# A change to a kernel

A Trainium2 kernel in raw Bass. Each change is traced through the code before it is run; then its result is given, and at the end why.

## The inputs

From the reference program:

~~~python
kernel_name = 'mk_decoder_postln_d1_seqx_r4_f9fe51'
~~~

The reference program's inputs, by name, type and shape:

~~~text
x: float32 [32, 100, 256]
ctx_1024: float32 [32, 361, 256]
mask_1xSxS2_ik1: int32 [1, 100, 361]
L0_attn_W_q: float32 [256, 256]
L0_attn_W_k: float32 [256, 256]
L0_attn_W_v: float32 [256, 256]
L0_attn_W_o: float32 [256, 256]
L0_attn_W_down_kv: float32 [256, 64]
L0_attn_W_up_k: float32 [64, 256]
L0_attn_W_up_v: float32 [64, 256]
L0_xattn_Wq: float32 [64, 256]
L0_xattn_bq: float32 [64]
L0_xattn_Wk: float32 [64, 256]
L0_xattn_bk: float32 [64]
L0_xattn_Wv: float32 [64, 256]
L0_xattn_bv: float32 [64]
L0_xattn_Wo: float32 [256, 64]
L0_xattn_bo: float32 [256]
L0_ffn_Wg: float32 [256, 16]
L0_ffn_bg: float32 [16]
L0_ffn_W1: float32 [16, 256, 1024]
L0_ffn_b1: float32 [16, 1024]
L0_ffn_W2: float32 [16, 1024, 256]
L0_ffn_b2: float32 [16, 256]
~~~

## The kernel

This version passes the check below. Parts that the changes do not touch are left out, as marked.

~~~python
from contextlib import ExitStack
import numpy as np
import concourse.bass as bass
from concourse import mybir
F32 = mybir.dt.float32
I32 = mybir.dt.int32
U32 = mybir.dt.uint32
ALU = mybir.AluOpType
ACT = mybir.ActivationFunctionType
AX_X = mybir.AxisListType.X
P = 128
B, S, D = 32, 100, 256
DC = D // P
H, HD = 16, 16
HQ = 4
HP = P // HD
Q = H // HQ
STRIP = P // HQ
DL = 64
M = 361
MT = [(0, 128), (128, 128), (256, 105)]
DK = 64
E, HID = 16, 1024
HC = HID // P
T = B * S
CAP = -(-T // E)
HALF = CAP // 2
ROW = 260
GATE, TOK = D, D + 1
FAR = 1.0e6
MASKED = -1.0e30
EPS = 1e-5
LOOP0, LOOP1 = 4, 14
STEPS = 20
C_ID, C_DEC, C_TRI, C_HM, C_REV, C_TOK = 0, 128, 228, 328, 336, 368
C_ALL = 400
def constants():
    c = np.zeros((P, C_ALL), np.float32)
    i = np.arange(S)
    c[:, C_ID:C_ID + P] = np.eye(P)
    t = i.astype(np.float32)
    c[:S, C_DEC:C_DEC + S] = np.exp(np.float32(-0.01) * np.abs(t[:, None] - t[None, :])) / np.float32(16.0)
    c[:S, C_TRI:C_TRI + S] = i[:, None] <= i[None, :]
    c[:, C_HM:C_HM + HP] = np.arange(P)[:, None] // HD == np.arange(HP)[None, :]
    c[:, C_REV:C_REV + 2 * E] = np.tile(E - np.arange(E), 2)[None, :]
    c[:S, C_TOK:C_TOK + B] = i[:, None] + S * np.arange(B)[None, :]
    return c
def decoder_kernel(nc, a, out):
    ctx = ExitStack()
    with ctx:
        def sb(name, shape, dt=F32):
            return ctx.enter_context(nc.sbuf_tensor(name, shape, dt))
        def sem(name):
            return ctx.enter_context(nc.semaphore(name))
        bank = [ctx.enter_context(nc.psum_tensor(f"bank{i}", [P, 512], F32)) for i in range(8)]
        psS, psT, psO, M0, M1, M2 = bank[0:2], bank[2:4], bank[4], bank[5], bank[6], bank[7]
# ... lines 57 to 60 left out
        tri = cst[0:S, C_TRI:C_TRI + S]
        hm = cst[:, C_HM:C_HM + HP]
        rev = cst[0:S, C_REV:C_REV + 2 * E].rearrange("p (s e) -> p s e", s=2)
        tok = cst[0:S, C_TOK:C_TOK + B]
        ones = sb("ones", [P, P])
# ... lines 66 to 116 left out
        x2 = sb("x2", [S, 2, D])
# ... lines 118 to 121 left out
        row = sb("row", [S, 2, ROW])
        lmax = sb("lmax", [S, 2])
        ld = sb("ld", [S, 2, E])
        le = sb("le", [S, 2, E])
        key = sb("key", [S, 2, E])
        kmax = sb("kmax", [S, 2])
        oh = sb("oh", [S, 2, E])
        seen = sb("seen", [S, E])
        pose = sb("pose", [S, 2, E])
        pos = sb("pos", [S, 2])
        over = sb("over", [S, 2])
        base = sb("base", [S, 2])
        slot = sb("slot", [S, 2], I32)
        den = sb("den", [S, 2])
# ... lines 136 to 148 left out
        slots = nc.dram_tensor("slots", [E * CAP, ROW], F32, kind="Internal").ap()
# ... lines 150 to 157 left out
        s_x1T, s_qh, s_kv, s_vh, s_B, s_BT, s_o, s_wo2, s_x2T, s_lg, s_cum = map(
            sem, "s_x1T s_qh s_kv s_vh s_B s_BT s_o s_wo2 s_x2T s_lg s_cum".split())
        s_bT, s_h, s_y = map(sem, "s_bT s_h s_y".split())
        e_q, e_v, e_exp, e_PT, e_x1T, e_qh, e_kv, e_vh, e_BT, e_B, e_o, e_x2T, e_le, e_row = map(
            sem, "e_q e_v e_exp e_PT e_x1T e_qh e_kv e_vh e_BT e_B e_o e_x2T e_le e_row".split())
        e_bT, e_h = map(sem, "e_bT e_h".split())
        d_msk, d_wc, d_lat, d_k, d_mul, d_max, d_rec, d_aT, d_z1, d_st1, d_mv1 = map(
            sem, "d_msk d_wc d_lat d_k d_mul d_max d_rec d_aT d_z1 d_st1 d_mv1".split())
        d_B, d_nm, d_rv, d_z2, d_st2, d_mv2, d_lg, d_st3, d_mv3 = map(
            sem, "d_B d_nm d_rv d_z2 d_st2 d_mv2 d_lg d_st3 d_mv3".split())
        d_lmax, d_ld, d_key, d_kmax, d_oh, d_pose, d_pos, d_base, d_slot, d_seen, d_den, d_row = map(
            sem, "d_lmax d_ld d_key d_kmax d_oh d_pose d_pos d_base d_slot d_seen d_den d_row".split())
# ... lines 170 to 175 left out
        o_row = [sem(f"o_row{i}") for i in range(2)]
        o_yo = [[sem(f"o_yo{i}{j}") for j in range(2)] for i in range(2)]
        class Step:
            def __init__(self, u, s):
                self.u, self.s = u, s
                self.peeled = isinstance(u, int)
            def live(self, k):
                return not self.peeled or 0 <= 2 * self.u + self.s - k < B
            def at(self, per, k, j):
                return self.u * (2 * per) + (per * (self.s - k) + j)
            def half_at(self, k):
                return self.u * 16 + (((self.s - k) // 2) + 1) * 16
            def par(self, k):
                return (self.s - k) % 2
            def pair_live(self, k):
                return not self.peeled or 0 <= self.u - k < B // 2
            def pair(self, k, per=1, j=1):
                return self.u * per + (j - k * per)
            def batch(self, k):
                return self.u * 2 + (self.s - k)
        def experts(eng, expert):
            for r in range(2):
                expert(0, r, r == 1, False, False)
            with eng.Fori(1, E // 2 - 1) as v:
                for r in range(2):
                    expert(v, r, True, True, False)
            for r in range(2):
                expert(E // 2 - 1, r, True, True, r == 1)
        def turns(eng, step):
            for u in range(LOOP0):
                for s in range(2):
                    step(Step(u, s))
            with eng.Fori(LOOP0, LOOP1) as u:
                for s in range(2):
                    step(Step(u, s))
            for u in range(LOOP1, STEPS):
                for s in range(2):
                    step(Step(u, s))
        N_W = 19
        N_SET = 11
        def waits(eng, *pairs):
            values = [v if isinstance(v, int) else eng.to_reg(v) for _, v in pairs]
            eng.wait_ge(l_w, 16)
            for (s_, _), v in zip(pairs, values):
                eng.wait_ge(s_, v)
# ... lines 221 to 226 left out
            def load_xT(t0):
                sp.dma_start(xT[:, :, :], xT_v[:, :, bass.ds(t0, 2 * S)]).then_inc(l_xT, 16)
            def load_xN(b, i):
                sp.dma_start(xN[:, i, :], a["x"][bass.ds(b, 1), :, :].rearrange("o s d -> (o s) d")).then_inc(l_xN[i], 16)
            def load_cT(b, i):
                sp.dma_start(cT[:, i, :, :], ctx_v[:, :, bass.ds(b, 1), :].rearrange("p c o m -> p c (o m)")).then_inc(l_cT[i], 16)
            def load_w1(e, r):
                sp.dma_start(w1[:, r, :, :], a["w1"][bass.ds(e, 1), :, :].rearrange("o (c p) h -> p (o c) h", p=P)).then_inc(l_w1[r], 16)
            def load_w2(e, r):
                sp.dma_start(w2[:, r, :, :], a["w2"][bass.ds(e, 1), :, :].rearrange("o (c p) h -> p (o c) h", p=P)).then_inc(l_w2[r], 16)
            def load_b1(e, r):
                sp.dma_start(b1[:, r, :], a["b1"][bass.ds(e, 1), :, :].rearrange("o p j -> p (o j)")).then_inc(l_w1[r], 16)
            def load_b2(e, r):
                sp.dma_start(b2[:, r, :], a["b2"][bass.ds(e, 1), :].broadcast_to([HALF, D])).then_inc(l_w2[r], 16)
            def load_bx(e, r):
                sp.dma_start(bx[:, r, :, :], slots[bass.ds(e * CAP, CAP), :].rearrange("(i p) c -> p i c", p=HALF)).then_inc(l_bx[r], 16)
            n = [0]
            def w(dst, src):
                sp.dma_start(dst, src).then_inc(l_w, 16)
                n[0] += 1
# ... lines 247 to 317 left out
        def _(pe):
            mm = pe.matmul
            def wait_latest(*users):
                for there, s_, value in users:
                    if there:
                        pe.wait_ge(s_, value)
                        return
# ... lines 325 to 333 left out
            def project_latent(p):
                pe.wait_ge(l_xT, p * 16)
                for c in range(DC):
                    i = mm(M1[0:DL, 0:2 * S], wc[:, c, :], xT[:, c, :], start=c == 0, stop=c == DC - 1)
                i.then_inc(s_lat, 1)
            def project_q():
                for o in range(DC):
                    for c in range(DC):
                        i = mm(M2[:, o * 2 * S:(o + 1) * 2 * S], wq[:, c, o * P:(o + 1) * P], xT[:, c, :],
                               start=c == 0, stop=c == DC - 1)
                i.then_inc(s_q, 1)
            def project_k(p):
                pe.wait_ge(d_lat, p)
                for o in range(DC):
                    i = mm(M0[:, o * 2 * S:(o + 1) * 2 * S], wuk[:, o * P:(o + 1) * P], latT[:, :], start=True, stop=True)
                i.then_inc(s_k, 1)
            project_latent(1)
            project_q()
            project_k(1)
            def project_v(st, bank_):
                mm(bank_[0:S, 0:D], latT[:, st.s * S:(st.s + 1) * S], wuv[:, :], start=True, stop=True).then_inc(s_v, 1)
            def slot0(st):
                s = st.s
                if st.live(5):
                    pe.wait_ge(e_o, st.at(1, 5, 1))
                    wait_latest((s == 0 and st.pair_live(0), e_q, st.pair(0)), (st.live(5), e_BT, st.at(1, 5, 1)))
                    mm(M2[0:S, 0:D], oT[:, :], xwo[:, :], start=True, stop=True).then_inc(s_wo2, 1)
                if st.live(3):
                    pe.wait_ge(l_cT[st.par(3)], st.half_at(3))
                    wait_latest((st.live(5), e_o, st.at(1, 5, 1)), (s == 0 and st.pair_live(0), d_lat, st.pair(0)),
                                (st.live(1), e_v, st.at(1, 1, 1)))
                    for c in range(DC):
                        i = mm(M1[:, 0:M], xwkv[:, c, :], cT[:, st.par(3), c, :], start=c == 0, stop=c == DC - 1)
                    i.then_inc(s_kv, 1)
                if s == 0 and st.pair_live(4):
                    pe.wait_ge(d_oh, st.pair(4))
                    wait_latest((st.pair_live(0), d_k, st.pair(0, 2, 2)), (st.live(4), d_B, st.at(1, 4, 1)),
                                (st.live(5), d_B, st.at(1, 5, 1)), (st.pair_live(5), d_pose, st.pair(5)))
                    mm(M0[0:S, 0:2 * E], tri, oh[:, :, :], start=True, stop=False)
                    mm(M0[0:S, 0:2 * E], ones[0:S, 0:S],
                       seen[:, :].rearrange("p (o e) -> p o e", o=1).broadcast_to([S, 2, E]), start=False, stop=False)
                    mm(M0[0:S, E:2 * E], ones[0:S, 0:S], oh[:, 0, :], start=False, stop=True).then_inc(s_cum, 1)
                if s == 1 and st.live(0):
                    wait_latest((st.live(4), d_B, st.at(1, 4, 1)), (st.live(3), d_z1, st.at(1, 3, 1)),
                                (st.live(0), d_k, st.pair(0, 2, 2)))
                    project_v(st, M0)
            def slot1(st):
                s = st.s
                if st.live(2):
                    pe.wait_ge(d_aT, st.at(1, 2, 1))
                    wait_latest((s == 0 and st.pair_live(4), d_pose, st.pair(4)), (s == 1 and st.live(0), e_v, st.at(1, 0, 1)),
                                (s == 0 and st.pair_live(0), d_k, st.pair(0, 2, 2)),
                                (st.live(4), d_B, st.at(1, 4, 1)), (st.live(3), d_z1, st.at(1, 3, 1)))
                    for c in range(DC):
                        i = mm(M0[0:S, 0:D], aT[:, c, :], wo[:, c, :], start=c == 0, stop=c == DC - 1)
                    i.then_inc(s_wo, 1)
                if st.live(6):
                    pe.wait_ge(p_x2, st.at(1, 6, 1))
                    wait_latest((st.live(5), d_z2, st.at(1, 5, 1)), (st.live(7), d_lg, st.at(1, 7, 1)))
                    for c in range(DC):
                        i = pe.transpose(M2[:, c * S:(c + 1) * S], x2[:, st.par(6), c * P:(c + 1) * P], ident[0:S, 0:S])
                    i.then_inc(s_x2T, 1)
                if st.live(3):
                    pe.wait_ge(p_x1, st.at(1, 3, 1))
                    pe.wait_ge(e_kv, st.at(1, 3, 1))
                    for c in range(DC):
                        i = pe.transpose(M1[:, c * S:(c + 1) * S], x1[:, st.par(3), c * P:(c + 1) * P], ident[0:S, 0:S])
                    i.then_inc(s_x1T, 1)
            def slot2(st):
                s = st.s
                if st.live(3):
                    pe.wait_ge(e_x1T, st.at(1, 3, 1))
                    for m, (m0, mn) in enumerate(MT):
                        i = pe.transpose(M1[0:mn, m * DK:(m + 1) * DK], kvT[DK:2 * DK, m0:m0 + mn],
                                         ident[DK:2 * DK, DK:2 * DK])
                    i.then_inc(s_vh, 1)
                    wait_latest((st.live(2), d_z1, st.at(1, 2, 1)), (s == 0 and st.pair_live(4), d_pose, st.pair(4)))
                    for c in range(DC):
                        i = mm(M0[0:DK, 0:S], xwq[:, c, :], x1T[:, c, :], start=c == 0, stop=c == DC - 1)
                    i.then_inc(s_qh, 1)
                if st.live(6):
                    pe.wait_ge(e_x2T, st.at(1, 6, 1))
                    for c in range(DC):
                        i = mm(M2[0:S, 0:E], x2T[:, c, :], wg[:, c, :], start=c == 0, stop=c == DC - 1)
                    i.then_inc(s_lg, 1)
            def slot3(st):
                s = st.s
                if s == 1 and st.pair_live(-1):
                    wait_latest((st.live(3), e_vh, st.at(1, 3, 1)), (st.live(1), e_v, st.at(1, 1, 1)))
                    project_latent(st.pair(-1))
                if s == 0 and st.live(0):
                    wait_latest((st.live(3), e_vh, st.at(1, 3, 1)), (True, d_lat, st.pair(0)))
                    project_v(st, M1)
                if st.live(4):
                    pe.wait_ge(e_B, st.at(1, 4, 1))
                    wait_latest((st.live(6), d_lg, st.at(1, 6, 1)), (st.live(5), d_z2, st.at(1, 5, 1)),
                                (st.pair_live(0), e_q, st.pair(0)))
                    for m, (m0, mn) in enumerate(MT):
                        i = pe.transpose(M2[0:mn, m * S:(m + 1) * S], pB[:, m0:m0 + mn], ident[0:S, 0:S])
                    i.then_inc(s_BT, 1)
                if st.live(3):
                    pe.wait_ge(e_qh, st.at(1, 3, 1))
                    mm(M0[0:S, 0:M], qhT[:, :], kvT[0:DK, :], start=True, stop=True).then_inc(s_B, 1)
            def ends(st):
                s = st.s
# ... lines 439 to 444 left out
                if st.live(4):
                    wait_latest((s == 1 and st.pair_live(-1), d_lat, st.pair(-1)), (s == 0 and st.live(0), e_v, st.at(1, 0, 1)),
                                (st.live(3), e_vh, st.at(1, 3, 1)), (st.live(5), e_o, st.at(1, 5, 1)))
                    for m, (m0, mn) in enumerate(MT):
# ... lines 449 to 495 left out
            def rows_in(r, loaded):
                pe.wait_ge(l_bx[r], loaded)
                for c in range(DC):
                    for i in range(2):
                        k = c * 2 + i
                        ins = pe.transpose(psX[:, k * HALF:(k + 1) * HALF], bx[:, r, i, c * P:(c + 1) * P], ident[0:HALF, 0:HALF])
                ins.then_inc(s_bT, 1)
# ... lines 503 to 529 left out
        def _(act):
            def copy(dst, src):
                return act.activation(dst, src, ACT.Copy)
            def put_q(p):
                act.wait_ge(s_q, p)
                copy(qT[:, :, :].rearrange("p c t -> p (c t)"), M2[:, 0:DC * 2 * S]).then_inc(e_q, 1)
            def put_v(st, bank_):
                act.wait_ge(s_v, st.at(1, 0, 1))
                for k in range(2):
                    i = copy(vS[:, st.s, :, :].rearrange("p (c k j) w -> p c k j w", c=DC, k=2)[:, :, k, :, k * HD:(k + 1) * HD],
                             bank_[0:S, 0:D].rearrange("p (c k j d) -> p c k j d", c=DC, k=2, j=HQ)[:, :, k, :, :])
                i.then_inc(e_v, 1)
            def probabilities(st, k, g):
                act.wait_ge(p_sub, st.at(Q, k, g + 1))
                if st.live(k + 1):
                    act.wait_ge(s_PT, st.at(Q, k + 1, g + 1))
                act.activation(pr[:, g * HQ:(g + 1) * HQ, :], sc[:, g * HQ:(g + 1) * HQ, :], ACT.Exp).then_inc(e_exp, 1)
            put_q(1)
            def step(st):
                s = st.s
                for g in range(Q):
                    if st.live(1):
                        act.wait_ge(s_PT, st.at(Q, 1, g + 1))
                        if g >= 2 or st.live(2):
                            act.wait_ge(s_PV, st.at(Q, 1, g - 1))
                        copy(pT[:, g % 2, :, :].rearrange("p h q -> p (h q)"), psT[g % 2][0:S, 0:HQ * S]).then_inc(e_PT, 1)
                    if g == 0:
                        if st.live(3):
                            act.wait_ge(s_kv, st.at(1, 3, 1))
                            if st.live(4):
                                act.wait_ge(s_B, st.at(1, 4, 1))
                            act.activation(kvT[:, :], M1[:, 0:M], ACT.Identity, bias=xbkv[:, :]).then_inc(e_kv, 1)
                        if s == 1 and st.live(0):
                            put_v(st, M0)
                        if st.live(1):
                            probabilities(st, 1, Q - 1)
                    if g == 1:
                        if st.live(6):
                            act.wait_ge(s_x2T, st.at(1, 6, 1))
                            copy(x2T[:, :, :].rearrange("p c q -> p (c q)"), M2[:, 0:DC * S]).then_inc(e_x2T, 1)
                        if st.live(3):
                            act.wait_ge(s_x1T, st.at(1, 3, 1))
                            copy(x1T[:, :, :].rearrange("p c q -> p (c q)"), M1[:, 0:DC * S]).then_inc(e_x1T, 1)
                    if g == 2:
                        if st.live(3):
                            act.wait_ge(s_vh, st.at(1, 3, 1))
                            copy(vh[:, st.par(3), 0:2, 0:DK], M1[:, 0:2 * DK].rearrange("p (m d) -> p m d", m=2))
                            copy(vh[0:MT[2][1], st.par(3), 2, 0:DK], M1[0:MT[2][1], 2 * DK:3 * DK]).then_inc(e_vh, 1)
                            act.wait_ge(s_qh, st.at(1, 3, 1))
                            act.activation(qhT[:, :], M0[0:DK, 0:S], ACT.Identity, bias=xbq[:, :]).then_inc(e_qh, 1)
                    if g == 3:
                        if s == 0 and st.live(0):
                            put_v(st, M1)
                        if st.live(4):
                            act.wait_ge(s_BT, st.at(1, 4, 1))
                            copy(pBT[:, 0:2, :].rearrange("p m q -> p (m q)"), M2[:, 0:2 * S])
                            copy(pBT[0:MT[2][1], 2, :], M2[0:MT[2][1], 2 * S:3 * S]).then_inc(e_BT, 1)
                    if g >= 1 and st.live(0):
                        probabilities(st, 0, g - 1)
                if s == 1 and st.pair_live(-1):
                    put_q(st.pair(-1))
                if st.live(3):
# ... lines 592 to 594 left out
                    act.activation(pB[:, :], sB[:, :], ACT.Exp, bias=nmB[:, :], scale=0.125,
                                   accum_out=rsB[:, st.par(3):st.par(3) + 1]).then_inc(e_B, 1)
                if st.live(4):
                    act.wait_ge(s_o, st.at(1, 4, 1))
                    copy(oT[:, :], M1[0:DK + 1, 0:S]).then_inc(e_o, 1)
                if st.live(6):
                    if st.live(8):
                        act.wait_ge(o_row[s], st.half_at(8))
                    copy(row[:, s, 0:D], x2[:, s, :]).then_inc(e_row, 1)
                if s == 1 and st.pair_live(3):
                    act.wait_ge(d_ld, st.pair(3))
                    act.activation(le[:, :, :], ld[:, :, :], ACT.Exp).then_inc(e_le, 1)
            turns(act, step)
            def rows_in(n, r):
                act.wait_ge(s_bT, n)
                copy(bxT[:, r, :, :].rearrange("p c t -> p (c t)"), psX[:, 0:DC * CAP]).then_inc(e_bT, 1)
            rows_in(1, 0)
            def expert(v, r, old1, old2, last):
                act.wait_ge(l_w1[r], v * 32 + 32)
                if old2:
                    act.wait_ge(s_y, v * 2 + (r - 1))
                for q in (0, 2):
                    act.wait_ge(s_h, v * 8 + (4 * r + q + 1))
                    for j in (2 * q, 2 * q + 1):
                        i = act.activation(hT[:, r, j, :], psH[q][:, (j % 2) * CAP:(j % 2 + 1) * CAP], ACT.Relu,
                                           bias=b1[:, r, j:j + 1])
                    i.then_inc(e_h, 1)
                if not last:
                    rows_in(v * 2 + (r + 2), 1 - r)
            experts(act, expert)
        @block.vector
        def _(dve):
            def normal_stats(z, stats, moments, s_z, n_z, s_st, s_mv, value):
                dve.wait_ge(s_z, n_z)
                dve.bn_stats(stats, z).then_inc(s_st, 1)
                waits(dve, (s_st, value))
                dve.bn_aggr(moments, stats).then_inc(s_mv, 1)
# ... lines 632 to 635 left out
            def put_latent(p):
                dve.wait_ge(s_lat, p)
                dve.tensor_copy(latT[:, :], M1[0:DL, 0:2 * S]).then_inc(d_lat, 1)
            def put_keys(p):
                dve.wait_ge(s_k, p)
                for i in range(2):
                    src = M0[:, 0:DC * 2 * S].rearrange("p (c o t) -> p c o t", c=DC, o=1)[:, :, :, i * S:(i + 1) * S]
                    dve.tensor_tensor(kM[:, i, :, :, :], src.broadcast_to([P, DC, HP, S]),
                                      hm.rearrange("p (o h q) -> p o h q", o=1, q=1).broadcast_to([P, DC, HP, S]),
                                      ALU.mult).then_inc(d_k, 1)
            put_latent(1)
            put_keys(1)
            def step(st):
                s = st.s
                if st.live(2):
# ... lines 651 to 655 left out
                    dve.tensor_tensor(aT[:, :, :].rearrange("p c q -> p (c q)"), psO[:, 0:DC * S], rec[:, :],
                                      ALU.mult).then_inc(d_aT, 1)
                if st.live(5):
                    dve.wait_ge(e_B, st.at(1, 5, 1))
                    dve.reciprocal(rvB[:, :], rsB[:, st.par(5):st.par(5) + 1]).then_inc(d_rv, 1)
                    dve.wait_ge(d_rv, st.at(1, 5, 1))
                    dve.wait_ge(s_wo2, st.at(1, 5, 1))
                    if st.live(6):
                        dve.wait_ge(p_x2, st.at(1, 6, 1))
                    dve.scalar_tensor_tensor(out=z2[:, :], in0=M2[0:S, 0:D], scalar=rvB[:, :], in1=x1[:, st.par(5), :],
                                             op0=ALU.mult, op1=ALU.add).then_inc(d_z2, 1)
                    normal_stats(z2[:, :], st2[:, :], mv2[:, :], d_z2, st.at(1, 5, 1), d_st2, d_mv2, st.at(1, 5, 1))
                for g in range(Q):
                    if st.live(0):
# ... lines 670 to 673 left out
                        dve.tensor_tensor(quad, psS[g % 2][0:S, 0:HQ * S].rearrange("p (h k) -> p h k", h=HQ),
                                          dec.rearrange("p (o k) -> p o k", o=1).broadcast_to([S, HQ, S]),
                                          ALU.mult).then_inc(d_mul, 1)
                        dve.wait_ge(d_mul, st.at(Q, 0, g + 1))
                        dve.tensor_reduce(mx[:, g * HQ:(g + 1) * HQ], quad, AX_X, ALU.max).then_inc(d_max, 1)
                    if g == 0 and s == 0 and st.pair_live(4):
                        dve.wait_ge(s_cum, st.pair(4))
                        dve.tensor_tensor(pose[:, :, :], M0[0:S, 0:2 * E].rearrange("p (s e) -> p s e", s=2), oh[:, :, :],
                                          ALU.mult).then_inc(d_pose, 1)
                        dve.tensor_tensor(seen[:, :], seen[:, :], oh[:, 0, :], ALU.add).then_inc(d_seen, 1)
                        dve.wait_ge(d_seen, st.pair(4, 2, 1))
                        dve.tensor_tensor(seen[:, :], seen[:, :], oh[:, 1, :], ALU.add).then_inc(d_seen, 1)
                        dve.wait_ge(d_pose, st.pair(4))
                        dve.tensor_reduce(pos[:, :], pose[:, :, :], AX_X, ALU.add).then_inc(d_pos, 1)
                        dve.wait_ge(d_pos, st.pair(4))
                        dve.tensor_scalar(over[:, :], pos[:, :], float(CAP), FAR, ALU.is_gt, ALU.mult)
                        dve.scalar_tensor_tensor(out=base[:, :], in0=kmax[:, :], scalar=-float(CAP), in1=pos[:, :],
                                                 op0=ALU.mult, op1=ALU.add).then_inc(d_base, 1)
                        dve.wait_ge(d_base, st.pair(4))
                        if st.pair_live(5):
                            dve.wait_ge(o_row[1], (st.pair(5)) * 16)
                        dve.scalar_tensor_tensor(out=slot[:, :], in0=base[:, :], scalar=float(E * CAP - 1), in1=over[:, :],
                                                 op0=ALU.add, op1=ALU.add).then_inc(d_slot, 1)
                        dve.wait_ge(e_le, st.pair(4))
                        dve.tensor_reduce(den[:, :], le[:, :, :], AX_X, ALU.add).then_inc(d_den, 1)
                        dve.wait_ge(d_den, st.pair(4))
                        dve.wait_ge(e_row, st.pair(4, 2, 2))
                        dve.reciprocal(row[:, :, GATE:GATE + 1], den[:, :].rearrange("p (s o) -> p s o", o=1)).then_inc(d_row, 1)
                        dve.tensor_copy(row[:, :, TOK:TOK + 1],
                                        tok[:, bass.ds(st.batch(8), 2)].rearrange("p (s o) -> p s o", o=1)).then_inc(d_row, 1)
                    if g == 1 and st.live(2):
                        dve.wait_ge(s_wo, st.at(1, 2, 1))
                        dve.wait_ge(l_xN[st.par(2)], st.half_at(2))
                        if st.live(3):
                            dve.wait_ge(p_x1, st.at(1, 3, 1))
                        dve.tensor_tensor(z1[:, :], M0[0:S, 0:D], xN[:, st.par(2), :], ALU.add).then_inc(d_z1, 1)
                        normal_stats(z1[:, :], st1[:, :], mv1[:, :], d_z1, st.at(1, 2, 1), d_st1, d_mv1, st.at(1, 2, 1))
                    if g == 2 and st.live(6):
                        dve.wait_ge(s_lg, st.at(1, 6, 1))
                        dve.tensor_tensor(lg[:, s, :], M2[0:S, 0:E], bg[:, :], ALU.add).then_inc(d_lg, 1)
                        if st.live(7):
                            dve.wait_ge(p_x3, st.at(1, 7, 1))
                        normal_stats(x2[:, s, :], st3[:, :], mv3[:, :], p_x2, st.at(1, 6, 1), d_st3, d_mv3, st.at(1, 6, 1))
                if s == 1 and st.pair_live(-1):
                    dve.wait_ge(s_v, st.at(1, 0, 1))
                    put_latent(st.pair(-1))
                if st.live(3):
                    waits(dve, (s_B, st.at(1, 3, 1)), *[(e_B, st.at(1, 4, 1))] * st.live(4))
                    dve.tensor_tensor_reduce(sB[:, :], M0[0:S, 0:M], msk[:, :], 1.0, -3.0e38, ALU.add, ALU.max,
                                             mxB[:, :]).then_inc(d_B, 1)
                    dve.wait_ge(d_B, st.at(1, 3, 1))
                    dve.tensor_scalar(nmB[:, :], mxB[:, :], -0.125, None, ALU.mult).then_inc(d_nm, 1)
                if s == 1 and st.pair_live(3):
                    dve.wait_ge(d_lg, st.pair(3, 2, 2))
                    dve.tensor_reduce(lmax[:, :], lg[:, :, :], AX_X, ALU.max).then_inc(d_lmax, 1)
                    dve.wait_ge(d_lmax, st.pair(3))
                    dve.tensor_tensor(ld[:, :, :], lg[:, :, :],
# ... lines 731 to 733 left out
                    dve.scalar_tensor_tensor(out=key[:, :, :], in0=ld[:, :, :], scalar=0.0, in1=rev,
                                             op0=ALU.is_ge, op1=ALU.mult).then_inc(d_key, 1)
                    dve.wait_ge(d_key, st.pair(3))
                    dve.tensor_reduce(kmax[:, :], key[:, :, :], AX_X, ALU.max).then_inc(d_kmax, 1)
                    dve.wait_ge(d_kmax, st.pair(3))
                    dve.tensor_tensor(oh[:, :, :], rev,
# ... lines 740 to 782 left out
        def _(pool):
# ... lines 784 to 792 left out
            pool.memset(vh[:, :, :, DK:DK + 1], 1.0).then_inc(p_set, 1)
            pool.memset(empty[:, 0:TOK], 0.0).then_inc(p_set, 1)
            pool.memset(empty[:, TOK:ROW], FAR).then_inc(p_set, 1)
            pool.memset(row[:, :, TOK + 1:ROW], 0.0).then_inc(p_row0, 1)
            pool.wait_ge(p_set, N_SET)
            def normalise(dst, z, mv, ve, rs, s_mv, s_ve, s_rs, s_x, value):
                pool.wait_ge(s_mv, value)
                pool.tensor_tensor(ve[:, :], mv[:, 1:2], epst[0:S, 0:1], ALU.add).then_inc(s_ve, 1)
                pool.wait_ge(s_ve, value)
                pool.tensor_tensor(rs[:, :], ve[:, :], half[0:S, 0:1], ALU.pow).then_inc(s_rs, 1)
                waits(pool, (s_rs, value))
                pool.tensor_scalar(dst, z, mv[:, 0:1], rs[:, 0:1], ALU.subtract, ALU.mult).then_inc(s_x, 1)
            def step(st):
                s = st.s
                for g in range(Q):
                    if g == 0 and st.live(3):
                        if st.live(5):
                            pool.wait_ge(d_z2, st.at(1, 5, 1))
                        normalise(x1[:, st.par(3), :], z1[:, :], mv1, ve1, rs1, d_mv1, p_ve1, p_rs1, p_x1, st.at(1, 3, 1))
                    if g == 1 and st.live(5):
                        if st.live(7):
                            pool.wait_ge(e_row, st.at(1, 7, 1))
                        normalise(x2[:, st.par(5), :], z2[:, :], mv2, ve2, rs2, d_mv2, p_ve2, p_rs2, p_x2, st.at(1, 5, 1))
                    if g == 3 and st.live(6):
                        if st.live(8):
                            pool.wait_ge(o_x3[s], st.half_at(8))
                        normalise(x3[:, s, :], x2[:, s, :], mv3, ve3, rs3, d_mv3, p_ve3, p_rs3, p_x3, st.at(1, 6, 1))
                    if st.live(0):
                        pool.wait_ge(d_max, st.at(Q, 0, g + 1))
                        quad = sc[:, g * HQ:(g + 1) * HQ, :]
                        pool.tensor_tensor(quad, quad,
                                           mx[:, g * HQ:(g + 1) * HQ].rearrange("p (h o) -> p h o", o=1).broadcast_to([S, HQ, S]),
                                           ALU.subtract).then_inc(p_sub, 1)
                    if g == 2 and s == 0 and st.pair_live(4):
                        waits(pool, (d_row, st.pair(4, 2, 2)), (d_slot, st.pair(4)), (o_empty, 16), (p_row0, 1))
                        for i in range(2):
                            pool.indirect_dma_start(slots, bass.IndirectOffsetOnAxis(ap=slot[:, i:i + 1].bitcast(U32), axis=0),
                                                    row[:, i, :], None, bounds_check=E * CAP - 1,
                                                    oob_is_err=False).then_inc(o_row[i], 16)
            turns(pool, step)
            out_v = out.rearrange("b s d -> (b s) d")
            for i in range(2):
                pool.wait_ge(o_x3[i], 16 * (B // 2))
            def expert(v, r, old1, old2, last):
# ... lines 837 to 839 left out
                pool.tensor_tensor(vef[:, :].rearrange("p (i o) -> p i o", o=1), mvf[:, :, 1:2],
                                   epst[0:HALF, 0:2].rearrange("p (i o) -> p i o", o=1), ALU.add).then_inc(p_vef, 1)
                pool.wait_ge(p_vef, n)
                pool.tensor_tensor(rsf[:, :], vef[:, :], half[0:HALF, 0:2], ALU.pow).then_inc(p_rsf, 1)
                for i in range(2):
                    waits(pool, (p_rsf, n), *[(o_yo[r][i], v * 16)] * old2)
                    pool.tensor_scalar(yo[:, r, i, :], zf[:, i, :], mvf[:, i, 0:1], rsf[:, i:i + 1],
                                       ALU.subtract, ALU.mult).then_inc(p_yo, 1)
                pool.wait_ge(d_tok, n)
                for i in range(2):
                    waits(pool, (p_yo, m + (1 + i)))
                    pool.indirect_dma_start(out_v, bass.IndirectOffsetOnAxis(ap=toki[:, r, i:i + 1].bitcast(U32), axis=0),
                                            yo[:, r, i, :], None, bounds_check=T - 1,
                                            oob_is_err=False).then_inc(o_yo[r][i], 16)
            experts(pool, expert)
def layout(x, ctx_1024, mask_1xSxS2_ik1, L0_attn_W_q, L0_attn_W_k, L0_attn_W_v, L0_attn_W_o, L0_attn_W_down_kv,
# ... lines 856 to 868 left out
def kernel(**inputs):
    import concourse.bacc as bacc
    from concourse.bass_utils import run_bass_kernel_spmd
    arrays = layout(**{k: np.asarray(v) for k, v in inputs.items()})
    nc = bacc.Bacc("TRN2", target_bir_lowering=False, num_devices=1)
    aps = {k: nc.dram_tensor(f"in_{k}", v.shape, mybir.dt.from_np(v.dtype), kind="ExternalInput").ap()
           for k, v in arrays.items()}
    out = nc.dram_tensor("out_0", (B, S, D), F32, kind="ExternalOutput").ap()
    decoder_kernel(nc, aps, out)
    r = run_bass_kernel_spmd(nc, [{f"in_{k}": v for k, v in arrays.items()}], core_ids=[0])
    return r.results[0]["out_0"]
~~~

## The check

Each version is built for the chip and then run in the instruction-level simulator with its race detector on. The run must end, and the outputs must be finite and agree with the reference within bounds. A version can fail by a data race, a semaphore race, a deadlock, NaN or inf, wrong values, a read of memory that it has not written, or a refusal by the build. The simulator fills memory that was never written with NaN and refuses most reads of bytes that still belong to an earlier tile. The race detector takes semaphore waits and drains, with what follows from them, as order. Queue order serves between TensorE's matmuls and transposes, except in the row-tile case below; on another engine it does not order a compute instruction's write after an earlier compute instruction's read, whatever the distance. It also counts as data races, when nothing orders them, two engines on one PSUM bank and 32-partition quadrant, reads included; two matmuls from different row tiles of one tiling mode into one bank and quadrant; and two Pool instructions in which different Q7 cores both read or both write the same 16 partitions, the cores being counted from each operand's start partition. A wait on an engine's compute instruction covers its earlier compute instructions. Most reads of SBUF or PSUM bytes last written under another tensor's name are refused, padding included.

## Change 1, to the kernel above

~~~diff
--- before.py
+++ after.py
@@ -354,6 +354,10 @@
                 mm(bank_[0:S, 0:D], latT[:, st.s * S:(st.s + 1) * S], wuv[:, :], start=True, stop=True).then_inc(s_v, 1)
             def slot0(st):
                 s = st.s
+                if s == 1 and st.live(0):
+                    wait_latest((st.live(4), d_B, st.at(1, 4, 1)), (st.live(3), d_z1, st.at(1, 3, 1)),
+                                (st.live(0), d_k, st.pair(0, 2, 2)))
+                    project_v(st, M0)
                 if st.live(5):
                     pe.wait_ge(e_o, st.at(1, 5, 1))
                     wait_latest((s == 0 and st.pair_live(0), e_q, st.pair(0)), (st.live(5), e_BT, st.at(1, 5, 1)))
@@ -365,23 +369,11 @@
                     for c in range(DC):
                         i = mm(M1[:, 0:M], xwkv[:, c, :], cT[:, st.par(3), c, :], start=c == 0, stop=c == DC - 1)
                     i.then_inc(s_kv, 1)
-                if s == 0 and st.pair_live(4):
-                    pe.wait_ge(d_oh, st.pair(4))
-                    wait_latest((st.pair_live(0), d_k, st.pair(0, 2, 2)), (st.live(4), d_B, st.at(1, 4, 1)),
-                                (st.live(5), d_B, st.at(1, 5, 1)), (st.pair_live(5), d_pose, st.pair(5)))
-                    mm(M0[0:S, 0:2 * E], tri, oh[:, :, :], start=True, stop=False)
-                    mm(M0[0:S, 0:2 * E], ones[0:S, 0:S],
-                       seen[:, :].rearrange("p (o e) -> p o e", o=1).broadcast_to([S, 2, E]), start=False, stop=False)
-                    mm(M0[0:S, E:2 * E], ones[0:S, 0:S], oh[:, 0, :], start=False, stop=True).then_inc(s_cum, 1)
-                if s == 1 and st.live(0):
-                    wait_latest((st.live(4), d_B, st.at(1, 4, 1)), (st.live(3), d_z1, st.at(1, 3, 1)),
-                                (st.live(0), d_k, st.pair(0, 2, 2)))
-                    project_v(st, M0)
             def slot1(st):
                 s = st.s
                 if st.live(2):
                     pe.wait_ge(d_aT, st.at(1, 2, 1))
-                    wait_latest((s == 0 and st.pair_live(4), d_pose, st.pair(4)), (s == 1 and st.live(0), e_v, st.at(1, 0, 1)),
+                    wait_latest((s == 1 and st.live(0), e_v, st.at(1, 0, 1)),
                                 (s == 0 and st.pair_live(0), d_k, st.pair(0, 2, 2)),
                                 (st.live(4), d_B, st.at(1, 4, 1)), (st.live(3), d_z1, st.at(1, 3, 1)))
                     for c in range(DC):
@@ -402,15 +394,24 @@
             def slot2(st):
                 s = st.s
                 if st.live(3):
-                    pe.wait_ge(e_x1T, st.at(1, 3, 1))
+                    waits(pe, (e_x1T, st.at(1, 3, 1)))
                     for m, (m0, mn) in enumerate(MT):
                         i = pe.transpose(M1[0:mn, m * DK:(m + 1) * DK], kvT[DK:2 * DK, m0:m0 + mn],
                                          ident[DK:2 * DK, DK:2 * DK])
                     i.then_inc(s_vh, 1)
-                    wait_latest((st.live(2), d_z1, st.at(1, 2, 1)), (s == 0 and st.pair_live(4), d_pose, st.pair(4)))
+                    wait_latest((st.live(2), d_z1, st.at(1, 2, 1)), (True, d_B, st.at(1, 4, 1)))
                     for c in range(DC):
                         i = mm(M0[0:DK, 0:S], xwq[:, c, :], x1T[:, c, :], start=c == 0, stop=c == DC - 1)
                     i.then_inc(s_qh, 1)
+                if s == 0 and st.pair_live(4):
+                    pe.wait_ge(d_oh, st.pair(4))
+                    wait_latest((st.live(6), e_x2T, st.at(1, 6, 1)), (st.live(5), d_z2, st.at(1, 5, 1)),
+                                (st.live(7), d_lg, st.at(1, 7, 1)), (st.pair_live(5), d_pose, st.pair(5)))
+                    places = M2[0:S, E:3 * E]
+                    mm(places, tri, oh[:, :, :], start=True, stop=False)
+                    mm(places, ones[0:S, 0:S],
+                       seen[:, :].rearrange("p (o e) -> p o e", o=1).broadcast_to([S, 2, E]), start=False, stop=False)
+                    mm(M2[0:S, 2 * E:3 * E], ones[0:S, 0:S], oh[:, 0, :], start=False, stop=True).then_inc(s_cum, 1)
                 if st.live(6):
                     pe.wait_ge(e_x2T, st.at(1, 6, 1))
                     for c in range(DC):
@@ -426,7 +427,7 @@
                     project_v(st, M1)
                 if st.live(4):
                     pe.wait_ge(e_B, st.at(1, 4, 1))
-                    wait_latest((st.live(6), d_lg, st.at(1, 6, 1)), (st.live(5), d_z2, st.at(1, 5, 1)),
+                    wait_latest((s == 0 and st.pair_live(4), d_pose, st.pair(4)), (st.live(6), d_lg, st.at(1, 6, 1)), (st.live(5), d_z2, st.at(1, 5, 1)),
                                 (st.pair_live(0), e_q, st.pair(0)))
                     for m, (m0, mn) in enumerate(MT):
                         i = pe.transpose(M2[0:mn, m * S:(m + 1) * S], pB[:, m0:m0 + mn], ident[0:S, 0:S])
@@ -554,13 +555,13 @@
                             act.wait_ge(s_PV, st.at(Q, 1, g - 1))
                         copy(pT[:, g % 2, :, :].rearrange("p h q -> p (h q)"), psT[g % 2][0:S, 0:HQ * S]).then_inc(e_PT, 1)
                     if g == 0:
+                        if s == 1 and st.live(0):
+                            put_v(st, M0)
                         if st.live(3):
                             act.wait_ge(s_kv, st.at(1, 3, 1))
                             if st.live(4):
                                 act.wait_ge(s_B, st.at(1, 4, 1))
                             act.activation(kvT[:, :], M1[:, 0:M], ACT.Identity, bias=xbkv[:, :]).then_inc(e_kv, 1)
-                        if s == 1 and st.live(0):
-                            put_v(st, M0)
                         if st.live(1):
                             probabilities(st, 1, Q - 1)
                     if g == 1:
@@ -570,6 +571,10 @@
                         if st.live(3):
                             act.wait_ge(s_x1T, st.at(1, 3, 1))
                             copy(x1T[:, :, :].rearrange("p c q -> p (c q)"), M1[:, 0:DC * S]).then_inc(e_x1T, 1)
+                        if st.live(7):
+                            if st.live(9):
+                                act.wait_ge(o_row[st.par(7)], st.half_at(9))
+                            copy(row[:, st.par(7), 0:D], x2[:, st.par(7), :]).then_inc(e_row, 1)
                     if g == 2:
                         if st.live(3):
                             act.wait_ge(s_vh, st.at(1, 3, 1))
@@ -597,10 +602,6 @@
                 if st.live(4):
                     act.wait_ge(s_o, st.at(1, 4, 1))
                     copy(oT[:, :], M1[0:DK + 1, 0:S]).then_inc(e_o, 1)
-                if st.live(6):
-                    if st.live(8):
-                        act.wait_ge(o_row[s], st.half_at(8))
-                    copy(row[:, s, 0:D], x2[:, s, :]).then_inc(e_row, 1)
                 if s == 1 and st.pair_live(3):
                     act.wait_ge(d_ld, st.pair(3))
                     act.activation(le[:, :, :], ld[:, :, :], ACT.Exp).then_inc(e_le, 1)
@@ -676,31 +677,6 @@
                                           ALU.mult).then_inc(d_mul, 1)
                         dve.wait_ge(d_mul, st.at(Q, 0, g + 1))
                         dve.tensor_reduce(mx[:, g * HQ:(g + 1) * HQ], quad, AX_X, ALU.max).then_inc(d_max, 1)
-                    if g == 0 and s == 0 and st.pair_live(4):
-                        dve.wait_ge(s_cum, st.pair(4))
-                        dve.tensor_tensor(pose[:, :, :], M0[0:S, 0:2 * E].rearrange("p (s e) -> p s e", s=2), oh[:, :, :],
-                                          ALU.mult).then_inc(d_pose, 1)
-                        dve.tensor_tensor(seen[:, :], seen[:, :], oh[:, 0, :], ALU.add).then_inc(d_seen, 1)
-                        dve.wait_ge(d_seen, st.pair(4, 2, 1))
-                        dve.tensor_tensor(seen[:, :], seen[:, :], oh[:, 1, :], ALU.add).then_inc(d_seen, 1)
-                        dve.wait_ge(d_pose, st.pair(4))
-                        dve.tensor_reduce(pos[:, :], pose[:, :, :], AX_X, ALU.add).then_inc(d_pos, 1)
-                        dve.wait_ge(d_pos, st.pair(4))
-                        dve.tensor_scalar(over[:, :], pos[:, :], float(CAP), FAR, ALU.is_gt, ALU.mult)
-                        dve.scalar_tensor_tensor(out=base[:, :], in0=kmax[:, :], scalar=-float(CAP), in1=pos[:, :],
-                                                 op0=ALU.mult, op1=ALU.add).then_inc(d_base, 1)
-                        dve.wait_ge(d_base, st.pair(4))
-                        if st.pair_live(5):
-                            dve.wait_ge(o_row[1], (st.pair(5)) * 16)
-                        dve.scalar_tensor_tensor(out=slot[:, :], in0=base[:, :], scalar=float(E * CAP - 1), in1=over[:, :],
-                                                 op0=ALU.add, op1=ALU.add).then_inc(d_slot, 1)
-                        dve.wait_ge(e_le, st.pair(4))
-                        dve.tensor_reduce(den[:, :], le[:, :, :], AX_X, ALU.add).then_inc(d_den, 1)
-                        dve.wait_ge(d_den, st.pair(4))
-                        dve.wait_ge(e_row, st.pair(4, 2, 2))
-                        dve.reciprocal(row[:, :, GATE:GATE + 1], den[:, :].rearrange("p (s o) -> p s o", o=1)).then_inc(d_row, 1)
-                        dve.tensor_copy(row[:, :, TOK:TOK + 1],
-                                        tok[:, bass.ds(st.batch(8), 2)].rearrange("p (s o) -> p s o", o=1)).then_inc(d_row, 1)
                     if g == 1 and st.live(2):
                         dve.wait_ge(s_wo, st.at(1, 2, 1))
                         dve.wait_ge(l_xN[st.par(2)], st.half_at(2))
@@ -714,6 +690,32 @@
                         if st.live(7):
                             dve.wait_ge(p_x3, st.at(1, 7, 1))
                         normal_stats(x2[:, s, :], st3[:, :], mv3[:, :], p_x2, st.at(1, 6, 1), d_st3, d_mv3, st.at(1, 6, 1))
+                    if g == 2 and s == 0 and st.pair_live(4):
+                        dve.wait_ge(s_cum, st.pair(4))
+                        dve.tensor_tensor(pose[:, :, :], M2[0:S, E:3 * E].rearrange("p (s e) -> p s e", s=2), oh[:, :, :],
+                                          ALU.mult).then_inc(d_pose, 1)
+                        dve.tensor_tensor(seen[:, :], seen[:, :], oh[:, 0, :], ALU.add).then_inc(d_seen, 1)
+                        dve.wait_ge(d_seen, st.pair(4, 2, 1))
+                        dve.tensor_tensor(seen[:, :], seen[:, :], oh[:, 1, :], ALU.add).then_inc(d_seen, 1)
+                        dve.wait_ge(d_pose, st.pair(4))
+                        dve.tensor_reduce(pos[:, :], pose[:, :, :], AX_X, ALU.add).then_inc(d_pos, 1)
+                        dve.wait_ge(d_pos, st.pair(4))
+                        dve.tensor_scalar(over[:, :], pos[:, :], float(CAP), FAR, ALU.is_gt, ALU.mult)
+                        dve.scalar_tensor_tensor(out=base[:, :], in0=kmax[:, :], scalar=-float(CAP), in1=pos[:, :],
+                                                 op0=ALU.mult, op1=ALU.add).then_inc(d_base, 1)
+                        dve.wait_ge(d_base, st.pair(4))
+                        if st.pair_live(5):
+                            for i in range(2):
+                                dve.wait_ge(o_row[i], (st.pair(5)) * 16)
+                        dve.scalar_tensor_tensor(out=slot[:, :], in0=base[:, :], scalar=float(E * CAP - 1), in1=over[:, :],
+                                                 op0=ALU.add, op1=ALU.add).then_inc(d_slot, 1)
+                        dve.wait_ge(e_le, st.pair(4))
+                        dve.tensor_reduce(den[:, :], le[:, :, :], AX_X, ALU.add).then_inc(d_den, 1)
+                        dve.wait_ge(d_den, st.pair(4))
+                        dve.wait_ge(e_row, st.pair(4, 2, 2))
+                        dve.reciprocal(row[:, :, GATE:GATE + 1], den[:, :].rearrange("p (s o) -> p s o", o=1)).then_inc(d_row, 1)
+                        dve.tensor_copy(row[:, :, TOK:TOK + 1],
+                                        tok[:, bass.ds(st.batch(8), 2)].rearrange("p (s o) -> p s o", o=1)).then_inc(d_row, 1)
                 if s == 1 and st.pair_live(-1):
                     dve.wait_ge(s_v, st.at(1, 0, 1))
                     put_latent(st.pair(-1))
@@ -809,7 +811,7 @@
                         if st.live(5):
                             pool.wait_ge(d_z2, st.at(1, 5, 1))
                         normalise(x1[:, st.par(3), :], z1[:, :], mv1, ve1, rs1, d_mv1, p_ve1, p_rs1, p_x1, st.at(1, 3, 1))
-                    if g == 1 and st.live(5):
+                    if g == 2 and st.live(5):
                         if st.live(7):
                             pool.wait_ge(e_row, st.at(1, 7, 1))
                         normalise(x2[:, st.par(5), :], z2[:, :], mv2, ve2, rs2, d_mv2, p_ve2, p_rs2, p_x2, st.at(1, 5, 1))
@@ -823,12 +825,11 @@
                         pool.tensor_tensor(quad, quad,
                                            mx[:, g * HQ:(g + 1) * HQ].rearrange("p (h o) -> p h o", o=1).broadcast_to([S, HQ, S]),
                                            ALU.subtract).then_inc(p_sub, 1)
-                    if g == 2 and s == 0 and st.pair_live(4):
+                    if g == (3 if s == 0 else 1) and st.pair_live(4):
                         waits(pool, (d_row, st.pair(4, 2, 2)), (d_slot, st.pair(4)), (o_empty, 16), (p_row0, 1))
-                        for i in range(2):
-                            pool.indirect_dma_start(slots, bass.IndirectOffsetOnAxis(ap=slot[:, i:i + 1].bitcast(U32), axis=0),
-                                                    row[:, i, :], None, bounds_check=E * CAP - 1,
-                                                    oob_is_err=False).then_inc(o_row[i], 16)
+                        pool.indirect_dma_start(slots, bass.IndirectOffsetOnAxis(ap=slot[:, s:s + 1].bitcast(U32), axis=0),
+                                                row[:, s, :], None, bounds_check=E * CAP - 1,
+                                                oob_is_err=False).then_inc(o_row[s], 16)
             turns(pool, step)
             out_v = out.rearrange("b s d -> (b s) d")
             for i in range(2):
~~~

### Trace

1. The hunks in order.
- PE `slot0`: `project_v(st, M0)` moves to the front; the cumulative-count matmuls leave M0 and `slot0`.
- PE `slot1`: the `d_pose` wait before the `wo` matmul into M0 is dropped.
- PE `slot2`: `e_x1T` goes through `waits`; the `qh` fallback becomes `d_B`; the count matmuls now write `M2[0:S, E:3*E]` (columns 16 to 47) ahead of the logits matmul (columns 0 to 15).
- PE `slot3`: `d_pose` heads the `wait_latest` before the transposes into M2.
- ACT: `put_v(st, M0)` moves ahead of the `kvT` copy; the `row` copy moves from lag 6 at step end to lag 7 at g == 1.
- DVE: the routing block moves from g == 0 to g == 2, reads M2, waits on both `o_row[i]`.
- Pool: the `x2` normalise moves from g == 1 to g == 2; the scatter splits into `row[:,0]` (s == 0, g == 3) and `row[:,1]` (s == 1, g == 1).

Notation: n = 2u + s. `at(1,k,1)` = n-k+1; `half_at(k)` = 16(u + (s-k)//2 + 1). The bodies of `ends`, the PE `step` and a few DVE waits are left out and are not guessed at.

2. Is M0 still guarded? At s == 1, `project_v` keeps its own wait (`d_B` >= n-3, raised in DVE step n-1). At s == 0 the `wo` matmul waits `d_k` >= `pair(0,2,2)` = 2u+2, the value the removed block waited on. For u >= 16 it falls to `d_B`, the last DVE read of M0 in step n-1. The new `qh` fallback applies only at n = 34, where `d_B` >= 31 is batch 30's read in step 33. ACT's `qhT` read of M0 is covered by the `e_qh` wait in `slot3`. M0 is closed by these waits.

3. M2 before the count matmuls. For u = 4..18, s = 0, `e_x2T` >= n-5 covers ACT's `x2T` read. DVE's `z2` read came earlier, since `slot1` waited `d_z2` >= n-4. At u = 19 (n = 38) `live(6)` and `live(5)` are false, so the wait is `d_lg` >= 32, raised in DVE step 37. ACT's last `x2T` read was already waited on by PE in step 37. No engine is on the bank at that point.

4. Does the logits matmul spoil the counts? Its `start=True` comes after the count group has ended. The Trainium skill, "PSUM — Partial Sum Buffer", states that such a matmul clears the written-bits of the bank but leaves the data. Columns 16 to 47 keep their sums. In the count group the first matmul writes all 32 columns and the third adds on columns 32 to 47, the s = 1 half.

5. M2 readers. DVE at g == 2 first waits `s_lg` >= n-5, reads logits, then waits `s_cum` and reads `pose`. The logits matmul follows the counts on PE, so both DVE reads come after all PE writes of `slot2`. `slot3` waits `d_pose`, which also covers the earlier logits read on DVE. At n = 36 and 38 `live(4)` is false and no transpose is issued. In step 37 `slot1` waits `d_lg` >= 31, raised in DVE step 36 just before the `pose` read of M2. That wait alone does not cover `pose`. It also waits `p_x2` >= 32, raised in Pool step 36 at g == 2, which precedes the scatter's `d_row` wait at g == 3. This is followed next.

6. Step 36 to 37 on M2. Step 36 is u = 18, s = 0: `pair_live(4)` holds (pair 14), so DVE reads `M2[0:S, 16:48]` for `pose` at g == 2. PE in step 37 has batch n-6 = 31 live and transposes `x2` into `M2[:, 0:200]`.
- PE waits in step 36 after `slot2`: `slot3` has `live(0)`, `live(4)` (batch 32) and `live(3)` all false, so the new `d_pose` wait is not emitted. The printed M1 part of `ends` needs `live(4)`, also false.
- PE step 37 `slot0`: `live(5)` is batch 32, false; `live(3)` and `live(0)` are false. No wait.
- `slot1`: `p_x2` >= 32, then `wait_latest`: `live(5)` false, `live(7)` (batch 30) true, so `d_lg` >= `at(1,7,1)` = 37-7+1 = 31.
- `d_lg` reaches 31 at DVE step 36, g == 2, on the logits add. The `pose` read is issued after `normal_stats`, later on the DVE queue.
- Pool's normalise for batch 31 (step 36, g == 2) waits `d_mv2` >= 32, from the top of DVE step 36, and `e_row` >= 30, from ACT step 36, g == 1. Both precede `pose`.

Nothing printed makes the step 37 transposes wait for `d_pose` >= 15. They write the same bank, the same partitions and the very columns 16 to 47 that DVE reads. In the passing code `pose` read M0 at g == 0, and the logits add was the last DVE read of M2.

7. Do earlier trips have this gap? For u = 4..17, s = 0, batch n-4 <= 30 is live and `slot3` waits `d_pose`, which closes it. At u = 19 no printed write of M2 follows inside the steps. Only the peeled step 36 is open.

8. The `x2` buffer. Pool step n writes `x2[par(5)]`, and `par(5)` = `par(7)`; ACT reads that half at g == 1 for batch n-7. Pool waits `e_row` >= n-6, the count after batch n-7's copy. ACT's read of batch n-7 follows ACT step n-1's wait on `s_x2T`, whose transposes waited `p_x2`. No cycle appears: ACT at g == 1 needs `s_x2T`, which needs `p_x2` from Pool step n-1.

9. The `row` buffer. For s = 0, ACT writes `row[:,1]` after `o_row[1]` >= 16(u-4); pair u-5's second row is scattered in Pool step (u-1, 1), giving u-4 scatters. For s = 1, ACT writes `row[:,0]` after `o_row[0]` >= 16(u-3), from Pool step (u, 0). DVE waits `e_row` >= 2u-6, reached at ACT step 2u, g == 1 (batch 2u-7). `slot` and the gate columns are rewritten after both `o_row[i]` >= 16(u-4). The counts agree, and the producers lie earlier in each chain.

10. `oh`, `kmax`, `seen`, `le`: the routing block still sits in step (u, 0), before the rewrite at the end of (u, 1); `seen` is updated after `s_cum`. A peeled `Step` and the loop use the same expressions.

11. Weighing. Steady state, values and semaphore counts hold. The one fault found is the unordered pair on M2: DVE's `pose` read in step 36 against PE's `x2` transposes in step 37. It rests on missing order rather than timing, so the detector should report it on any schedule, unless unprinted PE lines supply a later DVE wait. The forecast is a data race on PSUM bank M2 near the end of the pipeline.

Verdict before the run: it fails with a data race (chance of passing: 10 in 100).

### Result

The version failed with a data race.

~~~text
PsumBankConflict: PSUM bank conflict (core 0): PE WRITE(bank7) and the earlier DVE READ(bank7) both use PSUM bank 7, partitions 0-31, and nothing orders them: the earlier instruction is DVE instruction #999 and engine PE is only synchronized with DVE instructions through #996.
Prior Instruction I-4393 : DVE TensorTensor wait:S[s_cum]>=15 out=[dt.float32@pose_set:[[32, 100], [1, 32]]] in=[dt.float32@bank7_set+16:[[512, 100], [1, 32]], dt.float32@oh_set:[[32, 100], [1, 32]]] op=AluOpType.mult  update:S[d_pose]++1
Current Instruction I-2121 :  PE Matmult wait:S[d_lg]>=31 out=[dt.float32@bank7_set:[[512, 128], [1, 100]]] in=[dt.float32@cst_set:[[400, 100], [1, 100]], dt.float32@x2_set+256:[[512, 100], [1, 128]]] start_tensor_calc=True stop_tensor_calc=True is_transpose=True tile_size=(128, 128) tile_position=(0, 0) 
~~~

## Trying a fix

Step 6 found it: the DVE `pose` read waiting `s_cum` >= 15 meets PE's `x2` transpose in `slot1`, held only by `d_lg` >= 31. At s == 1 a `d_pose` candidate must stand behind `d_z2` and before `d_lg`; other printed M2 writes are covered.

~~~diff
--- before.py
+++ after.py
@@ -382,5 +382,6 @@
                 if st.live(6):
                     pe.wait_ge(p_x2, st.at(1, 6, 1))
-                    wait_latest((st.live(5), d_z2, st.at(1, 5, 1)), (st.live(7), d_lg, st.at(1, 7, 1)))
+                    wait_latest((st.live(5), d_z2, st.at(1, 5, 1)), (s == 1 and st.pair_live(4), d_pose, st.pair(4)),
+                                (st.live(7), d_lg, st.at(1, 7, 1)))
                     for c in range(DC):
                         i = pe.transpose(M2[:, c * S:(c + 1) * S], x2[:, st.par(6), c * P:(c + 1) * P], ident[0:S, 0:S])
~~~

At u = 18, s = 1 the wait becomes `d_pose` >= 15, raised by the very read in the message, and it also covers the earlier logits read. Where `live(5)` holds, `d_z2` still wins, so other trips keep their waits. DVE reaches that read in step 36 without anything from PE step 37, so no deadlock is expected. The risk left is a later fault in step 38 or the left-out expert lines that this message hid. Chance of passing: 86 in 100.

The patched version passed the check.

The run confirms that the `slot1` wait removes the reported race and that the check finds no other; the patched version was not run on a chip. The patch cures the fault. The new candidate is chosen only at u = 18, s = 1, so no other step gains order. There the `x2` transposes now wait for the `pose` read, which is the order that was missing.

## Why change 1 failed

The check's rule decides the case: two engines on one PSUM bank and quadrant need an order between them, reads included. A count raised before the bank's last reader does not supply it. Before the change, these `slot1` lines were safe because `pose` read M0 and the logits add was DVE's last read of M2.

A chip is exposed too: the Trainium skill, "PSUM — Partial Sum Buffer", states that such an overlap raises a collision error and corrupts reads, and the transpose can overwrite the counts before they are read.

The trace in hindsight. Step 6 decided it and holds: it named both sides of the conflict and the wait that falls short. Steps 6, 7 and 11 rested on the left-out PE `step` and part of `ends` holding no later DVE wait. The message settles that, since PE was synchronized with DVE only through #996 and `pose` is #999. The patched version alters only the `slot1` wait and passes, so the check found nothing in the places closed by steps 2 to 4 and 7 to 10. Step 6 also says that the `e_row` count precedes `pose`. Nothing printed orders the ACT copy that raises it against that read, and the argument needs only that the count does not wait for `pose`.

To carry over. When a PSUM read moves to another bank or behind the instruction that raises an existing semaphore, run every `wait_latest` chain before that bank's next write through the peeled last steps, where `live(k)` turns false and an earlier fallback is chosen. Check that the chosen count, or another wait that the writer has already passed, orders the write after the bank's new last reader.
